# Preparation of the expert-sorted row buffer at the start of the expert phase

A Trainium2 kernel in raw Bass, reviewed for correctness before it was run.

## The reference

~~~python
import numpy as np
import jax
import jax.numpy as jnp
def _softmax(x, axis=-1):
    return jax.nn.softmax(x, axis=axis)
def _gelu(x):
    return jax.nn.gelu(x, approximate=True)
def _silu(x):
    return jax.nn.silu(x)
def _sigmoid(x):
    return jax.nn.sigmoid(x)
def _layernorm(x, axis=-1, eps=1e-05):
    m = jnp.mean(x, axis=axis, keepdims=True)
    v = jnp.var(x, axis=axis, keepdims=True)
    return (x - m) / jnp.sqrt(v + eps)
def _scatter_add(tgt, idx, src, axis=0):
    return tgt.at[idx].add(src)
def _segment_sum(src, seg, n):
    return jax.ops.segment_sum(src, seg, n)
kernel_name = 'mk_flamingo_gated_d1_seqx_r8_b656b7'
def setup_inputs(seed: int=0):
    np.random.seed(seed)
    _w = jnp.asarray
    def _rec_inputs():
        import jax
        import jax.numpy as jnp
        _rk = jax.random.key(seed)
        x = -0.000125 + 0.9999 * jax.random.normal(jax.random.fold_in(_rk, 1), (32, 100, 256), jnp.float32)
        _lenS = 100 - jax.random.randint(jax.random.fold_in(_rk, 7), (32,), 0, max(1, 100 // 4) + 1, jnp.int32)
        _lenS2 = 1444 - jax.random.randint(jax.random.fold_in(_rk, 8), (32,), 0, max(1, 1444 // 4) + 1, jnp.int32)
        _ctx_2048P = jax.random.normal(jax.random.fold_in(_rk, 11), (32, 16, 256), jnp.float32)
        _ctx_2048c = jax.random.dirichlet(jax.random.fold_in(_rk, 511), 0.3 * jnp.ones((16,), jnp.float32), (32, 1444))
        _ctx_2048t = jnp.einsum('bsk,bkd->bsd', _ctx_2048c, _ctx_2048P)
        _ctx_2048t = _ctx_2048t * jax.lax.rsqrt(jnp.mean(jnp.square(_ctx_2048t)) + 1e-12) * 0.953939
        ctx_2048 = 4.13588e-05 + 0.999923 * (_ctx_2048t + 0.3 * jax.random.normal(jax.random.fold_in(_rk, 611), (32, 1444, 256), jnp.float32))
        _g = jax.random.normal(jax.random.fold_in(_rk, 9001), (2, 1), jnp.float32)
        _g = jnp.sign(_g) * jnp.maximum(jnp.abs(_g), 1.0) + (_g == 0) * 1.0
        g_xattn = _g[0]
        g_ffn = _g[1]
        return (x, ctx_2048, g_xattn, g_ffn)
    x, ctx_2048, g_xattn, g_ffn = _rec_inputs()
    def _L0_xattn_setup():
        import jax, jax.numpy as jnp
        import numpy as np
        D_MODEL = 256
        NUM_HEADS = 16
        HEAD_DIM = D_MODEL // NUM_HEADS
        key = jax.random.key(seed)
        ks = jax.random.split(key, 10)
        B, S, T = (4, 512, 128)
        s = 1.0 / np.sqrt(D_MODEL)
        inp = {'query': jax.random.normal(ks[0], (B, S, D_MODEL), jnp.float32), 'key_value': jax.random.normal(ks[1], (B, T, D_MODEL), jnp.float32), 'Wq': jax.random.normal(ks[2], (D_MODEL, D_MODEL), jnp.float32) * s, 'bq': jnp.zeros((D_MODEL,), jnp.float32), 'Wk': jax.random.normal(ks[3], (D_MODEL, D_MODEL), jnp.float32) * s, 'bk': jnp.zeros((D_MODEL,), jnp.float32), 'Wv': jax.random.normal(ks[4], (D_MODEL, D_MODEL), jnp.float32) * s, 'bv': jnp.zeros((D_MODEL,), jnp.float32), 'Wo': jax.random.normal(ks[5], (D_MODEL, D_MODEL), jnp.float32) * s, 'bo': jnp.zeros((D_MODEL,), jnp.float32)}
        return inp
    _L0_xattn_all = _L0_xattn_setup()
    _L0_xattn_in = {k: v for k, v in _L0_xattn_all.items() if k in ('Wq', 'bq', 'Wk', 'bk', 'Wv', 'bv', 'Wo', 'bo')}
    del _L0_xattn_all
    def _L0_ffn_setup():
        import jax, jax.numpy as jnp
        import numpy as np
        E, K = (12, 3)
        B, S, H, I = (2, 256, 256, 640)
        def _forward(x, Wr, br, w1, b1, w2, b2, Wp1, bp1, Wp2, bp2):
            logits = jnp.einsum('bsh,he->bse', x, Wr) + br
            probs = jax.nn.softmax(logits, axis=-1)
            top_vals, top_idx = jax.lax.top_k(probs, K)
            ew = jax.nn.softmax(top_vals, axis=-1)
            out = jnp.zeros_like(x)
            for e in range(E):
                sel = top_idx == e
                mask = sel.any(axis=-1)
                cnt = sel.sum()
                w_e = jnp.sum(jnp.where(sel, ew, 0.0)) / jnp.maximum(cnt, 1).astype(ew.dtype)
                h = jax.nn.relu(jnp.einsum('bsh,hi->bsi', x, w1[e]) + b1[e])
                h = jnp.einsum('bsi,ih->bsh', h, w2[e]) + b2[e]
                out = out + mask[..., None].astype(x.dtype) * (w_e * h)
            pooled = out.mean(axis=1)
            phi = jax.nn.sigmoid(jax.nn.relu(pooled @ Wp1 + bp1) @ Wp2 + bp2)
            phi_mask = (phi > 0.7).astype(out.dtype)[:, :, None]
            return out * (1.0 - phi_mask * 0.8)
        key = jax.random.key(seed)
        ks = jax.random.split(key, 8)
        sH = np.float32(1.0 / np.sqrt(H))
        sI = np.float32(1.0 / np.sqrt(I))
        sH2 = np.float32(1.0 / np.sqrt(H // 2))
        return {'hidden_states': jax.random.normal(ks[0], (B, S, H), jnp.float32), 'Wr': jax.random.normal(ks[1], (H, E), jnp.float32) * sH, 'br': jnp.zeros((E,), jnp.float32), 'w1': jax.random.normal(ks[2], (E, H, I), jnp.float32) * sH, 'b1': jnp.zeros((E, I), jnp.float32), 'w2': jax.random.normal(ks[3], (E, I, H), jnp.float32) * sI, 'b2': jnp.zeros((E, H), jnp.float32), 'Wp1': jax.random.normal(ks[4], (H, H // 2), jnp.float32) * sH, 'bp1': jnp.zeros((H // 2,), jnp.float32), 'Wp2': jax.random.normal(ks[5], (H // 2, 1), jnp.float32) * sH2, 'bp2': jnp.zeros((1,), jnp.float32)}
    _L0_ffn_all = _L0_ffn_setup()
    _L0_ffn_in = {k: v for k, v in _L0_ffn_all.items() if k in ('Wr', 'br', 'w1', 'b1', 'w2', 'b2', 'Wp1', 'bp1', 'Wp2', 'bp2')}
    del _L0_ffn_all
    return {'x': x, 'ctx_2048': ctx_2048, 'g_xattn': g_xattn, 'g_ffn': g_ffn, 'L0_xattn_Wq': _L0_xattn_in['Wq'], 'L0_xattn_bq': _L0_xattn_in['bq'], 'L0_xattn_Wk': _L0_xattn_in['Wk'], 'L0_xattn_bk': _L0_xattn_in['bk'], 'L0_xattn_Wv': _L0_xattn_in['Wv'], 'L0_xattn_bv': _L0_xattn_in['bv'], 'L0_xattn_Wo': _L0_xattn_in['Wo'], 'L0_xattn_bo': _L0_xattn_in['bo'], 'L0_ffn_Wr': _L0_ffn_in['Wr'], 'L0_ffn_br': _L0_ffn_in['br'], 'L0_ffn_w1': _L0_ffn_in['w1'], 'L0_ffn_b1': _L0_ffn_in['b1'], 'L0_ffn_w2': _L0_ffn_in['w2'], 'L0_ffn_b2': _L0_ffn_in['b2'], 'L0_ffn_Wp1': _L0_ffn_in['Wp1'], 'L0_ffn_bp1': _L0_ffn_in['bp1'], 'L0_ffn_Wp2': _L0_ffn_in['Wp2'], 'L0_ffn_bp2': _L0_ffn_in['bp2']}
def reference(x, ctx_2048, g_xattn, g_ffn, L0_xattn_Wq, L0_xattn_bq, L0_xattn_Wk, L0_xattn_bk, L0_xattn_Wv, L0_xattn_bv, L0_xattn_Wo, L0_xattn_bo, L0_ffn_Wr, L0_ffn_br, L0_ffn_w1, L0_ffn_b1, L0_ffn_w2, L0_ffn_b2, L0_ffn_Wp1, L0_ffn_bp1, L0_ffn_Wp2, L0_ffn_bp2):
    import jax
    import jax.numpy as jnp
    def _L0_xattn_ref(query, key_value, Wq, bq, Wk, bk, Wv, bv, Wo, bo):
        import jax, jax.numpy as jnp
        import numpy as np
        D_MODEL = 256
        NUM_HEADS = 16
        HEAD_DIM = D_MODEL // NUM_HEADS
        B, S, _ = query.shape
        T = key_value.shape[1]
        Q = query @ Wq.T + bq
        K = key_value @ Wk.T + bk
        V = key_value @ Wv.T + bv
        Q = Q.reshape(B, S, NUM_HEADS, HEAD_DIM).transpose(0, 2, 1, 3)
        K = K.reshape(B, T, NUM_HEADS, HEAD_DIM).transpose(0, 2, 1, 3)
        V = V.reshape(B, T, NUM_HEADS, HEAD_DIM).transpose(0, 2, 1, 3)
        scale = 1.0 / np.sqrt(HEAD_DIM).astype(np.float32)
        scores = jnp.einsum('bhsd,bhtd->bhst', Q, K) * scale
        attn = jax.nn.softmax(scores, axis=-1)
        ctx = jnp.einsum('bhst,bhtd->bhsd', attn, V)
        ctx = ctx.transpose(0, 2, 1, 3).reshape(B, S, D_MODEL)
        return ctx @ Wo.T + bo
    def _L0_ffn_ref(hidden_states, Wr, br, w1, b1, w2, b2, Wp1, bp1, Wp2, bp2):
        import jax, jax.numpy as jnp
        import numpy as np
        E, K = (12, 3)
        B, S, H, I = (2, 256, 256, 640)
        def _forward(x, Wr, br, w1, b1, w2, b2, Wp1, bp1, Wp2, bp2):
            logits = jnp.einsum('bsh,he->bse', x, Wr) + br
            probs = jax.nn.softmax(logits, axis=-1)
            top_vals, top_idx = jax.lax.top_k(probs, K)
            ew = jax.nn.softmax(top_vals, axis=-1)
            out = jnp.zeros_like(x)
            for e in range(E):
                sel = top_idx == e
                mask = sel.any(axis=-1)
                cnt = sel.sum()
                w_e = jnp.sum(jnp.where(sel, ew, 0.0)) / jnp.maximum(cnt, 1).astype(ew.dtype)
                h = jax.nn.relu(jnp.einsum('bsh,hi->bsi', x, w1[e]) + b1[e])
                h = jnp.einsum('bsi,ih->bsh', h, w2[e]) + b2[e]
                out = out + mask[..., None].astype(x.dtype) * (w_e * h)
            pooled = out.mean(axis=1)
            phi = jax.nn.sigmoid(jax.nn.relu(pooled @ Wp1 + bp1) @ Wp2 + bp2)
            phi_mask = (phi > 0.7).astype(out.dtype)[:, :, None]
            return out * (1.0 - phi_mask * 0.8)
        return _forward(hidden_states, Wr, br, w1, b1, w2, b2, Wp1, bp1, Wp2, bp2)
    x = x + jnp.tanh(g_xattn[0]) * _L0_xattn_ref(_layernorm(x, axis=-1), ctx_2048, L0_xattn_Wq, L0_xattn_bq, L0_xattn_Wk, L0_xattn_bk, L0_xattn_Wv, L0_xattn_bv, L0_xattn_Wo, L0_xattn_bo)
    x = x + jnp.tanh(g_ffn[0]) * _L0_ffn_ref(_layernorm(x, axis=-1), L0_ffn_Wr, L0_ffn_br, L0_ffn_w1, L0_ffn_b1, L0_ffn_w2, L0_ffn_b2, L0_ffn_Wp1, L0_ffn_bp1, L0_ffn_Wp2, L0_ffn_bp2)
    return x
_drawn_inputs = setup_inputs
def setup_inputs(seed=0):
    import zlib
    import numpy as np
    out = dict(_drawn_inputs(seed))
    spreads = {'L0_xattn_bq': (0.0, 0.1),
     'L0_xattn_bk': (0.0, 0.1),
     'L0_xattn_bv': (0.0, 0.1),
     'L0_xattn_bo': (0.0, 0.1),
     'L0_ffn_br': (0.0, 0.1),
     'L0_ffn_b1': (0.0, 0.1),
     'L0_ffn_b2': (0.0, 0.1),
     'L0_ffn_bp1': (0.0, 0.1)}
    factors = {}
    for name, (base, spread) in spreads.items():
        noise = np.random.default_rng([zlib.crc32(name.encode()), seed]).standard_normal(out[name].shape)
        drawn = base * np.exp(spread * noise) if base else spread * noise
        out[name] = jnp.asarray(drawn.astype(out[name].dtype))
    for name, factor in factors.items():
        out[name] = (out[name] * factor).astype(out[name].dtype)
    return out
~~~

## The kernel before

This version passed the check below.

Parts that the change does not touch are left out, as marked.

~~~python
import concourse.bass as bass
from concourse import mybir
from contextlib import ExitStack
F32 = mybir.dt.float32
F32R = mybir.dt.float32r
I32 = mybir.dt.int32
U32 = mybir.dt.uint32
ALU = mybir.AluOpType
ACT = mybir.ActivationFunctionType
AX = mybir.AxisListType
B, SQ, D, T = 32, 100, 256, 1444
NH, HD = 16, 16
KD = D // 128
NT = (T + 127) // 128
TW = [min(128, T - 128 * i) for i in range(NT)]
TPC = 4
NC = NT // TPC
CW = [sum(TW[TPC * j:TPC * j + TPC]) for j in range(NC)]
NP = NH // 2
UH = 4
MAXES = NC * NH
VW = HD + 1
SCALE = 1.0 / float(HD) ** 0.5
EPS = 1e-5
NE, TOPK, FF = 12, 3, 640
FM = FF // 128
RT = 256
TILES = (B * SQ * TOPK + NE * (RT - 1)) // RT
REGION = B * SQ + RT
XW = D + NE + 1
SLOTS = B * SQ
NCMP = (B * SQ + RT - 1) // RT
AT_XQ, AT_MAX, AT_NEG, AT_SCORE, AT_PV, AT_POST = -5, 6, 18, 20, 21, 33
FIRST, LAST = AT_XQ - 3, NT * (B - 1) + AT_POST + 13
PROBS = 10
SMALL = {AT_XQ: "xq", AT_XQ + 1: "qt", AT_NEG: "nm", AT_POST: "ut", AT_POST + 1: "at", AT_POST + 2: "o",
         AT_POST + 4: "xt", AT_POST + 5: "lg", AT_POST + 9: "px"}
CONST_SLOT = 3
# ... lines 39 to 46 left out
SMALL_NO = {job: n for n, job in enumerate(job for g in range(FIRST, LAST) for job in small_jobs(g))}
# ... lines 48 to 50 left out
def program(nc, x, ctxT, g_xattn, g_ffn, wqT, bq, wkT, bk, wvT, bv, woT, bo, wr, br,
            w1, b1, w2, b2, wp1, bp1, wp2, bp2, out):
    xs = nc.dram_tensor("rows_by_expert", [NE * REGION, XW], F32, kind="Internal").ap()
    ys = nc.dram_tensor("results_by_token", [1 + SLOTS + TILES * RT, D], F32, kind="Internal").ap()
    x1s = nc.dram_tensor("after_attention", [B, SQ, D], F32, kind="Internal").ap()
    qd = nc.dram_tensor("queries", [2, 32, 2 * KD, 4, SQ], F32, kind="Internal").ap()
    with ExitStack() as ctx:
        counts = ctx.enter_context(nc.sbuf_tensor("counts", [SQ, 2 * NE], F32))
        attention(nc, x, ctxT, g_xattn, wqT, bq, wkT, bk, wvT, bv, woT, bo, wr, br,
                  xs, x1s, qd, counts)
        experts(nc, xs, ys, x1s, counts, g_ffn, w1, b1, w2, b2, wp1, bp1, wp2, bp2, out)
def attention(nc, x, ctxT, g_xattn, wqT, bq, wkT, bk, wvT, bv, woT, bo, wr, br,
              xs, x1s, qd, counts):
    with ExitStack() as ctx:
        def sb(name, shape, dt=F32):
            return ctx.enter_context(nc.sbuf_tensor(name, shape, dt))
        def pb(name, shape):
            return ctx.enter_context(nc.psum_tensor(name, shape, F32))
        def sem(name):
            return ctx.enter_context(nc.semaphore(name))
# ... lines 71 to 91 left out
        eps = sb("eps", [SQ, 1])
        zero = sb("zero_col", [128, 1])
        ctx_raw = sb("ctx_raw", [128, KD, 128 * TPC])
        ctx_hi = sb("ctx_hi", [128, 2, KD, 128 * TPC], F32R)
# ... lines 96 to 200 left out
        N_WEIGHTS, N_CONST, ROW = 9, 8 + NE + TOPK, 76
# ... lines 202 to 204 left out
        def _(sp):
# ... lines 206 to 222 left out
            for g in range(FIRST, LAST):
# ... lines 224 to 240 left out
                if g == -1:
                    sp.wait_ge(const_ready, N_CONST)
                    for p in range(2):
                        row = k_stack[p][96:97, :, :].rearrange("p j t -> p (j t)").bitcast(F32)
                        for i in range(2):
                            sp.dma_start(row[:, ROW * ROW * i:ROW * ROW * (i + 1)],
                                         ones[0:ROW, 0:ROW]).then_inc(ones_rows, 16)
                b = batch_at(g, AT_XQ + 3)
# ... lines 249 to 285 left out
        def _(pool):
            pool.memset(zero[:], 0.0).then_inc(const_ready, 1)
            pool.memset(ident[:], 0.0).then_inc(pool_setup, 1)
            pool.wait_ge(pool_setup, 1)
# ... lines 290 to 294 left out
            def constants():
# ... lines 296 to 303 left out
                for e in range(NE):
                    pool.memset(base[:, e:e + 1], float(e * REGION)).then_inc(const_ready, 1)
                for k in range(TOPK):
                    pool.memset(kth[:, k, :], float(k)).then_inc(const_ready, 1)
# ... lines 308 to 311 left out
            def split(c):
# ... lines 313 to 316 left out
                pool.tensor_tensor(ctx_hi[a], ctx_raw[:, :, 0:CW[j]],
                                   zero[:].unsqueeze(2).broadcast_to([128, KD, CW[j]]),
                                   ALU.add).then_inc(ctx_hi_ready, 1)
                wait(pool, ctx_hi_ready, c + 1)
# ... lines 321 to 328 left out
            for g in range(FIRST, LAST):
# ... lines 330 to 349 left out
                if b is not None:
                    wait(pool, row_ready, b + 1)
                    pool.tensor_tensor(counts[:], counts[:], chosen[:], ALU.add).then_inc(counted, 1)
                    for k in range(TOPK):
                        pool.indirect_dma_start(
                            out=xs, out_offset=bass.IndirectOffsetOnAxis(ap=row_of[:, k:k + 1], axis=0),
                            in_=x_row[:], in_offset=None).then_inc(scattered, 16)
            pool.wait_ge(counted, B + 1)
# ... lines 358 to 781 left out
                if kind == "lg":
                    for k in range(KD):
                        ins = pe.matmul(bank[0:SQ, 0:NE], xnT[:, k, :], wr_sb[:, k, :],
                                        start=(k == 0), stop=(k == KD - 1))
                if kind == "px":
                    wait(pe, chosen_ready, b + 1)
                    wait(pe, counted, b + 1)
                    if b == 0:
                        pe.wait_ge(const_ready, N_CONST)
                    pe.matmul(bank[0:SQ, 0:NE], tri[:], chosen[:, 0:NE], start=True, stop=False)
                    ins = pe.matmul(bank[0:SQ, 0:NE], ones[:], counts[:, 0:NE], start=False, stop=True)
                ins.then_inc(small_done, 1)
            for g in range(FIRST, LAST):
                scores(g, 0)
                maxes(g, 0)
                values(g, 0)
                for kind, b in small_jobs(g):
                    if kind == "nm":
                        small_job(kind, b)
                scores(g, 1)
                maxes(g, 1)
                keys_of(g)
                times_v(g)
                scores(g, 2)
                maxes(g, 2)
                values(g, 1)
                scores(g, 3)
                maxes(g, 3)
                for kind, b in small_jobs(g):
                    if kind != "nm":
                        small_job(kind, b)
def experts(nc, xs, ys, x1s, counts, g_ffn, w1, b1, w2, b2, wp1, bp1, wp2, bp2, out):
    with ExitStack() as ctx:
        def sb(name, shape, dt=F32):
            return ctx.enter_context(nc.sbuf_tensor(name, shape, dt))
        def pb(name, shape):
            return ctx.enter_context(nc.psum_tensor(name, shape, F32))
        def sem(name):
            return ctx.enter_context(nc.semaphore(name))
        RB, AHEAD, OUT = RT // 128, 4, 3
        COPIES, PARTS, TPP = 1, 5, B * SQ // 128
        ident = sb("ident2", [128, 128])
        ones = sb("ones2", [SQ, 128])
        tile_no_i = sb("tile_no_i", [128, TILES], I32)
        tile_no = sb("tile_no", [128, TILES])
        full_i = sb("full_i", [128, NCMP], I32)
        full = sb("full", [128, NCMP])
        first_i = sb("first_i", [128, NE], I32)
        first = sb("first", [128, NE])
        zero = sb("zero", [128, RB, XW])
        spare_i = sb("spare_i", [128, TILES * RB], I32)
        spare = sb("spare", [128, TILES * RB])
        wexp = sb("wexp", [128, NE + 1])
        totals = sb("totals", [128, 2 * NE])
        tmp = sb("tmp", [128, NE])
        more = sb("more", [128, NE, NCMP])
        ntiles = sb("ntiles", [128, NE])
        ends = sb("ends", [128, NE])
        zeros_e = sb("zeros_e", [128, NE])
        past = sb("past", [128, TILES, NE])
        skipped = sb("skipped", [128, TILES, NE])
        t_exp = sb("t_exp", [128, TILES])
        t_before = sb("t_before", [128, TILES])
        t_valid = sb("t_valid", [128, TILES])
        t_row = sb("t_row", [128, TILES])
        pad = sb("pad", [128, NE])
        table = sb("table", [128, 3 * TILES + NE], I32)
        x_t = [sb(f"x_t{p}", [128, RB, XW]) for p in range(AHEAD)]
        w1_raw = [sb(f"w1_raw{p}", [128, KD, FF]) for p in range(2)]
        w2_raw = [sb(f"w2_raw{p}", [128, FM, D]) for p in range(2)]
        b1_c = [sb(f"b1_c{p}", [128, FM]) for p in range(2)]
        b2_b = [sb(f"b2_b{p}", [128, D]) for p in range(2)]
        xT = sb("xT", [128, KD, RT])
        hid = [sb(f"hid{p}", [128, FM, RT]) for p in range(2)]
        y_t = [sb(f"y_t{p}", [128, RB, D]) for p in range(OUT)]
        b2_w = [sb(f"b2_w{p}", [128, D]) for p in range(2)]
        no_slot = sb("no_slot", [128, RB])
        slot = [sb(f"slot{p}", [128, RB], U32) for p in range(AHEAD)]
        x1 = sb("x1_all", [128, TPP, D])
        res = [sb(f"res{k}", [128, TPP, D]) for k in range(COPIES)]
        part_sum = sb("part_sum", [128, PARTS, D])
        of_batch = sb("of_batch", [128, B])
        to_rows = sb("to_rows", [B, 128])
        wp1_sb = sb("wp1_sb", [128, KD, 128])
        bp1_c = sb("bp1_c", [128, 1])
        wp2_c = sb("wp2_c", [128, 1])
        bp2_c = sb("bp2_c", [B, 1])
        gate_raw = sb("gate2_raw", [128, 1])
        gate = sb("gate2", [128, 1])
        pooled = sb("pooled", [128, KD, B])
        hidden = sb("hidden", [128, B])
        phi = sb("phi", [B, 5])
        factor = sb("factor", [128, 1])
        xT_ps = pb("xT_ps", [128, KD * RT])
        h_ps = [pb(f"h_ps{c}", [128, 512]) for c in range(FM)]
        y_ps = [pb(f"y_ps{r}", [128, 512]) for r in range(RB)]
        consts = sem("consts")
        own = sem("own2")
        totals_done = sem("totals_done")
        table_ready = sem("table_ready")
        cleared = sem("cleared")
        x_in = [sem(f"x_in{p}") for p in range(AHEAD)]
        w1_in = [sem(f"w1_in{p}") for p in range(2)]
        w2_in = [sem(f"w2_in{p}") for p in range(2)]
        b1_in = [sem(f"b1_in{p}") for p in range(2)]
        b2_in = [sem(f"b2_in{p}") for p in range(2)]
        xT_done = sem("xT_done")
        xT_ready = sem("xT_ready")
        h_done = sem("h_done")
        h_relu = sem("h_relu")
        slot_ready = sem("slot_ready")
        no_slot_ready = sem("no_slot_ready")
        b2_w_ready = sem("b2_w_ready")
        y_done = sem("y_done")
        y_read = sem("y_read")
        y_stored = [sem(f"y_stored{p}") for p in range(OUT)]
        always = sem("always2")
        own_pool = sem("own_pool")
        masks = sem("masks")
        res_cleared = sem("res_cleared")
        loaded = sem("loaded3")
        x1_in = sem("x1_in")
        res_in = [sem(f"res_in{i}") for i in range(PARTS)]
        added = sem("added")
        part_ready = sem("part_ready")
        pooled_done = sem("pooled_done")
        gate_done = sem("gate_done")
        pooled_ready = sem("pooled_ready")
        hidden_done = sem("hidden_done")
        hidden_ready = sem("hidden_ready")
        phi_done = sem("phi_done")
        phi_in = sem("phi_in")
        exp_ready = sem("exp_ready")
        phi_own = sem("phi_own")
        phi_ready = sem("phi_ready")
        factor_done = sem("factor_done")
        factor_ready = sem("factor_ready")
        final = sem("final")
        stored = sem("stored")
        pool_ps, mlp_ps, phi_ps, factor_ps = h_ps[0], h_ps[1], h_ps[2], h_ps[3]
        pieces = [slice(TPP // PARTS * i, TPP // PARTS * (i + 1)) for i in range(PARTS)]
        results = [ys[1 + B * SQ * k:1 + B * SQ * (k + 1), :].rearrange("(p i) d -> p i d", i=TPP)
                   for k in range(COPIES)]
        def turns(eng, turn):
            for t in range(TILES + 1):
                turn(t, t % 2, t // 2)
        def on(t):
            return 0 <= t < TILES
        def nth(s, par, d=0):
            return s + (par + d) // 2 + 1
        block = ctx.enter_context(nc.Block())
        @block.gpsimd
        def _(pool):
            pool.memset(ident[:], 0.0).then_inc(own, 1)
            pool.memset(zero[:], 0.0).then_inc(always, 1)
            pool.memset(ones[:], 1.0).then_inc(consts, 1)
            pool.memset(zeros_e[:], 0.0).then_inc(consts, 1)
            pool.iota(tile_no_i[:], pattern=[[1, TILES]], base=0, channel_multiplier=0).then_inc(consts, 1)
            pool.iota(full_i[:], pattern=[[RT, NCMP]], base=0, channel_multiplier=0).then_inc(consts, 1)
            pool.iota(first_i[:], pattern=[[REGION, NE]], base=0, channel_multiplier=0).then_inc(consts, 1)
            pool.iota(spare_i[:], pattern=[[128, TILES * RB]], base=1 + SLOTS,
                      channel_multiplier=1).then_inc(consts, 1)
            pool.wait_ge(own, 1)
            pool.affine_select(out=ident[:], in_=ident[:], compare_op=ALU.not_equal, fill=1.0, base=0,
                               pattern=[[-1, 128]], channel_multiplier=1).then_inc(consts, 1)
            pool.memset(of_batch[:], 1.0).then_inc(own_pool, 1)
            pool.memset(to_rows[:], 1.0).then_inc(own_pool, 1)
            pool.wait_ge(own_pool, 2)
            pool.affine_select(out=of_batch[:], in_=of_batch[:], compare_op=ALU.is_ge, fill=0.0, base=0,
                               pattern=[[-4, B]], channel_multiplier=1).then_inc(own_pool, 1)
            pool.wait_ge(own_pool, 3)
            pool.affine_select(out=of_batch[:], in_=of_batch[:], compare_op=ALU.is_ge, fill=0.0, base=3,
                               pattern=[[4, B]], channel_multiplier=-1).then_inc(masks, 1)
            pool.wait_ge(masks, 1)
            pool.affine_select(out=to_rows[:], in_=to_rows[:], compare_op=ALU.is_ge, fill=0.0, base=0,
                               pattern=[[1, 128]], channel_multiplier=-4).then_inc(own_pool, 1)
            pool.wait_ge(own_pool, 4)
            pool.affine_select(out=to_rows[:], in_=to_rows[:], compare_op=ALU.is_ge, fill=0.0, base=3,
                               pattern=[[-1, 128]], channel_multiplier=4).then_inc(masks, 1)
            def turn(t, par, s):
                if on(t - 1):
                    pool.wait_ge(always, 1)
                    if t == 1:
                        pool.wait_ge(res_cleared, 16)
                    if t > 1:
                        pool.wait_ge(y_stored[(t - 2) % OUT], 16 * RB * ((t - 2) // OUT + 1))
                    for r in range(RB):
                        pool.wait_ge(y_read, RB * (t - 1) + r + 1)
                        pool.indirect_dma_start(
                            out=ys, out_offset=bass.IndirectOffsetOnAxis(
                                ap=slot[(t - 1) % AHEAD][:, r:r + 1], axis=0),
                            in_=y_t[(t - 1) % OUT][:, r, :], in_offset=None,
                            compute_op=ALU.add).then_inc(y_stored[(t - 1) % OUT], 16)
            turns(pool, turn)
            for p in range(OUT):
                pool.wait_ge(y_stored[p], 16 * RB * len(range(p, TILES, OUT)))
        @block.sync
        def _(sp):
            sp.wait_ge(table_ready, 1)
            sp.wait_ge(always, 1)
            for e in range(NE):
                row = sp.value_load(table[0:1, 3 * TILES + e:3 * TILES + e + 1], min_val=0,
                                    max_val=NE * REGION - RT)
                sp.dma_start(xs[bass.ds(row, RT), :].rearrange("(r p) d -> p r d", p=128),
                             zero[:]).then_inc(cleared, 16)
            sp.wait_ge(cleared, 16 * NE)
            def load_rows(t):
                row = sp.value_load(table[0:1, bass.ds(t + TILES, 1)], min_val=0, max_val=NE * REGION - RT)
                wait(sp, xT_done, t - AHEAD + 1)
                wait(sp, slot_ready, t - AHEAD + 1)
                sp.wait_ge(always, 1)
                sp.dma_start(x_t[t % AHEAD][:], xs[bass.ds(row, RT), :].rearrange("(r p) d -> p r d", p=128)
                             ).then_inc(x_in[t % AHEAD], 16)
            def load_weights(t, par):
                expert = sp.value_load(table[0:1, bass.ds(t, 1)], min_val=0, max_val=NE - 1)
                wait(sp, h_done, FM * (t - 1))
                sp.wait_ge(always, 1)
                sp.dma_start(w1_raw[par][:], w1[expert]).then_inc(w1_in[par], 16)
                wait(sp, h_relu, FM * (t - 1))
                sp.wait_ge(always, 1)
                sp.dma_start(b1_c[par][:], b1[expert]).then_inc(b1_in[par], 16)
                wait(sp, y_done, RB * (t - 1))
                sp.wait_ge(always, 1)
                sp.dma_start(w2_raw[par][:], w2[expert]).then_inc(w2_in[par], 16)
            def turn(t, par, s):
                if on(t + AHEAD - 1):
                    load_rows(t + AHEAD - 1)
                if on(t + 2):
                    load_weights(t + 2, par)
            load_rows(0)
            load_weights(0, 0)
            load_rows(1)
            load_weights(1, 1)
            load_rows(2)
            sp.dma_start(wp1_sb[:], wp1).then_inc(loaded, 16)
            sp.dma_start(bp1_c[:], bp1).then_inc(loaded, 16)
            sp.dma_start(wp2_c[:], wp2).then_inc(loaded, 16)
            sp.dma_start(bp2_c[:], bp2.partition_broadcast(B)).then_inc(loaded, 16)
            sp.dma_start(gate_raw[:], g_ffn.partition_broadcast(128)).then_inc(loaded, 16)
            turns(sp, turn)
            for p in range(OUT):
                sp.wait_ge(y_stored[p], 16 * RB * len(range(p, TILES, OUT)))
            for i in range(PARTS):
                for k in range(COPIES):
                    sp.dma_start(res[k][:, pieces[i], :], results[k][:, pieces[i], :]).then_inc(res_in[i], 16)
            for i in range(PARTS):
                sp.wait_ge(final, i + 1)
                sp.dma_start(out.rearrange("b (q i) d -> (b q) i d", i=TPP)[:, pieces[i], :],
                             x1[:, pieces[i], :]).then_inc(stored, 16)
            sp.wait_ge(stored, 16 * PARTS)
        @block.scalar
        def _(act):
            def load_b2(t, par):
                expert = act.value_load(table[0:1, bass.ds(t, 1)], min_val=0, max_val=NE - 1)
                act.dma_start(b2_b[par][:], b2[expert].partition_broadcast(128)).then_inc(b2_in[par], 16)
            def x_copy(t):
                wait(act, h_done, FM * t)
                act.activation(xT[:].rearrange("p k t -> p (k t)"), xT_ps[:], ACT.Copy).then_inc(xT_ready, 1)
            act.wait_ge(always, 1)
            act.dma_start(results[0], zero[:, 0:1, 0:D].broadcast_to([128, TPP, D])).then_inc(res_cleared, 16)
            act.wait_ge(table_ready, 1)
            load_b2(0, 0)
            wait(act, xT_done, 1)
            x_copy(0)
            def turn(t, par, s):
                if on(t):
                    for c in range(FM):
                        wait(act, h_done, FM * t + c + 1)
                        if c == 0:
                            wait(act, b1_in[par], 16 * nth(s, par))
                            wait(act, y_done, RB * (t - 1))
                        act.activation(hid[par][:, c, :], h_ps[c][:, 0:RT], ACT.Relu,
                                       bias=b1_c[par][:, c:c + 1]).then_inc(h_relu, 1)
                if on(t + 1):
                    wait(act, xT_done, t + 2)
                    x_copy(t + 1)
                if on(t + 1):
                    wait(act, b2_w_ready, t)
                    load_b2(t + 1, 1 - par)
                if t == 8:
                    act.dma_start(x1[:], x1s.rearrange("b (q i) d -> (b q) i d", i=TPP)).then_inc(x1_in, 16)
            turns(act, turn)
            act.wait_ge(loaded, 16 * 5)
            act.activation(gate[:], gate_raw[:], ACT.Tanh).then_inc(gate_done, 1)
            act.wait_ge(pooled_done, 1)
            act.activation(pooled[:].rearrange("p k b -> p (k b)"), pool_ps[:, 0:KD * B], ACT.Copy,
                           scale=1.0 / SQ).then_inc(pooled_ready, 1)
            act.wait_ge(hidden_done, 1)
            act.activation(hidden[:], mlp_ps[:, 0:B], ACT.Relu, bias=bp1_c[:]).then_inc(hidden_ready, 1)
            act.wait_ge(phi_done, 1)
            act.activation(phi[:, 3:4], phi_ps[0:B, 0:1], ACT.Identity, bias=bp2_c[:]).then_inc(phi_in, 1)
            act.wait_ge(phi_in, 1)
            act.activation(phi[:, 0:1], phi[:, 3:4], ACT.Exp, scale=-1.0).then_inc(exp_ready, 1)
        @block.vector
        def _(dve):
            n_own = [1]
            def link(ins):
                n_own[0] += 1
                ins.then_inc(own, 1)
                dve.wait_ge(own, n_own[0])
            def wide(ap, shape, axis):
                return ap.unsqueeze(axis).broadcast_to(shape)
            dve.wait_ge(own, 1)
            dve.wait_ge(consts, 7)
            link(dve.tensor_copy(tile_no[:], tile_no_i[:]))
            link(dve.tensor_copy(full[:], full_i[:]))
            link(dve.tensor_copy(first[:], first_i[:]))
            link(dve.tensor_copy(spare[:], spare_i[:]))
            dve.wait_ge(totals_done, 1)
            link(dve.tensor_copy(totals[:], y_ps[0][:, 0:2 * NE]))
            link(dve.tensor_scalar(tmp[:], totals[:, 0:NE], 1.0, None, ALU.max))
            link(dve.reciprocal(tmp[:], tmp[:]))
            link(dve.memset(wexp[:, NE:NE + 1], 0.0))
            link(dve.tensor_tensor(wexp[:, 0:NE], totals[:, NE:2 * NE], tmp[:], ALU.mult))
            link(dve.tensor_tensor(more[:], wide(totals[:, 0:NE], [128, NE, NCMP], 2),
                                   wide(full[:], [128, NE, NCMP], 1), ALU.is_gt))
            link(dve.tensor_reduce(ntiles[:], more[:], AX.X, ALU.add))
            link(dve.tensor_tensor_scan(ends[:], ntiles[:], zeros_e[:], 0.0, ALU.add, ALU.add))
            link(dve.tensor_tensor(past[:], wide(ends[:], [128, TILES, NE], 1),
                                   wide(tile_no[:], [128, TILES, NE], 2), ALU.is_le))
            link(dve.tensor_tensor(skipped[:], past[:], wide(ntiles[:], [128, TILES, NE], 1), ALU.mult))
            link(dve.tensor_reduce(t_exp[:], past[:], AX.X, ALU.add))
            link(dve.tensor_reduce(t_before[:], skipped[:], AX.X, ALU.add))
            link(dve.tensor_scalar(t_valid[:], t_exp[:], float(NE) - 0.5, float(RT), ALU.is_lt, ALU.mult))
            link(dve.tensor_copy(table[:, 2 * TILES:3 * TILES], t_exp[:]))
            link(dve.tensor_scalar(t_exp[:], t_exp[:], float(NE - 1), None, ALU.min))
            link(dve.tensor_tensor(t_row[:], tile_no[:], t_before[:], ALU.subtract))
            link(dve.tensor_tensor(t_row[:], t_row[:], t_valid[:], ALU.mult))
            link(dve.scalar_tensor_tensor(t_row[:], t_exp[:], float(REGION), t_row[:], ALU.mult, ALU.add))
            link(dve.tensor_tensor(pad[:], first[:], totals[:, 0:NE], ALU.add))
            link(dve.tensor_copy(table[:, 0:TILES], t_exp[:]))
            link(dve.tensor_copy(table[:, TILES:2 * TILES], t_row[:]))
            dve.tensor_copy(table[:, 3 * TILES:], pad[:]).then_inc(table_ready, 1)
            def places(t):
                column = dve.value_load(table[0:1, bass.ds(t + 2 * TILES, 1)], min_val=0, max_val=NE)
                wait(dve, x_in[t % AHEAD], 16 * (t // AHEAD + 1))
                wait(dve, slot_ready, t)
                of_rows = x_t[t % AHEAD][:, :, bass.ds(column + D, 1)].rearrange("p r o -> p (r o)")
                dve.scalar_tensor_tensor(no_slot[:], of_rows, 0.0, spare[:, bass.ds(t * RB, RB)],
                                         ALU.is_equal, ALU.mult).then_inc(no_slot_ready, 1)
                wait(dve, no_slot_ready, t + 1)
                if t >= AHEAD:
                    dve.wait_ge(y_stored[(t - AHEAD) % OUT], 16 * RB * ((t - AHEAD) // OUT + 1))
                dve.tensor_tensor(slot[t % AHEAD][:], no_slot[:], of_rows, ALU.add).then_inc(slot_ready, 1)
            places(0)
            def turn(t, par, s):
                if on(t + 1):
                    places(t + 1)
                if on(t - 1):
                    expert = dve.value_load(table[0:1, bass.ds(t - 1 + 2 * TILES, 1)], min_val=0, max_val=NE)
                    weight = wexp[:, bass.ds(expert, 1)]
                    wait(dve, b2_in[1 - par], 16 * nth(s, par, -1))
                    wait(dve, y_read, RB * (t - 2))
                    dve.tensor_scalar(b2_w[1 - par][:], b2_b[1 - par][:], weight, None, ALU.mult).then_inc(b2_w_ready, 1)
                    wait(dve, b2_w_ready, t)
                    if t - 1 >= OUT:
                        dve.wait_ge(y_stored[(t - 1) % OUT], 16 * RB * ((t - 1) // OUT))
                    for r in range(RB):
                        wait(dve, y_done, RB * (t - 1) + r + 1)
                        dve.scalar_tensor_tensor(y_t[(t - 1) % OUT][:, r, :], y_ps[r][:, 0:D], weight, b2_w[1 - par][:],
                                                 ALU.mult, ALU.add).then_inc(y_read, 1)
            turns(dve, turn)
            for i in range(PARTS):
                dve.wait_ge(res_in[i], 16 * COPIES)
                dve.tensor_reduce(part_sum[:, i, :], res[0][:, pieces[i], :].rearrange("p i d -> p d i"), AX.X,
                                  ALU.add).then_inc(part_ready, 1)
            dve.wait_ge(exp_ready, 1)
            dve.tensor_scalar(phi[:, 1:2], phi[:, 0:1], 1.0, None, ALU.add).then_inc(phi_own, 1)
            dve.wait_ge(phi_own, 1)
            dve.reciprocal(phi[:, 2:3], phi[:, 1:2]).then_inc(phi_own, 1)
            dve.wait_ge(phi_own, 2)
            dve.tensor_scalar(phi[:, 1:2], phi[:, 2:3], 0.7, None, ALU.is_gt).then_inc(phi_own, 1)
            dve.wait_ge(phi_own, 3)
            dve.tensor_scalar(phi[:, 4:5], phi[:, 1:2], -0.8, 1.0, ALU.mult, ALU.add).then_inc(phi_ready, 1)
            dve.wait_ge(factor_done, 1)
            dve.wait_ge(gate_done, 1)
            dve.tensor_scalar(factor[:], factor_ps[:, 0:1], gate[:], None, ALU.mult).then_inc(factor_ready, 1)
            dve.wait_ge(factor_ready, 1)
            dve.wait_ge(x1_in, 16)
            for i in range(PARTS):
                dve.scalar_tensor_tensor(x1[:, pieces[i], :], res[0][:, pieces[i], :], factor[:], x1[:, pieces[i], :],
                                         ALU.mult, ALU.add).then_inc(final, 1)
        @block.tensor
        def _(pe):
            pe.wait_ge(consts, 7)
            pe.matmul(y_ps[0][:, 0:2 * NE], ones[:], counts[:], start=True, stop=True).then_inc(totals_done, 1)
            def transpose_x(t):
                wait(pe, x_in[t % AHEAD], 16 * (t // AHEAD + 1))
                wait(pe, xT_ready, t)
                for k in range(KD):
                    for r in range(RB):
                        ins = pe.transpose(xT_ps[:, k * RT + 128 * r:k * RT + 128 * r + 128],
                                           x_t[t % AHEAD][:, r, 128 * k:128 * k + 128], ident[:])
                ins.then_inc(xT_done, 1)
            transpose_x(0)
            def turn(t, par, s):
                if on(t):
                    wait(pe, w1_in[par], 16 * nth(s, par))
                    wait(pe, xT_ready, t + 1)
                    for c in range(FM):
                        wait(pe, h_relu, FM * (t - 1) + c + 1)
                        for k in range(KD):
                            ins = pe.matmul(h_ps[c][:, 0:RT], w1_raw[par][:, k, 128 * c:128 * c + 128], xT[:, k, :],
                                            start=(k == 0), stop=(k == KD - 1))
                        ins.then_inc(h_done, 1)
                if on(t + 1):
# ... lines 1188 to 1217 left out
def kernel(**inputs):
# ... lines 1219 to 1243 left out
    args = [nc.dram_tensor(k, v.shape, F32, kind="ExternalInput").ap() for k, v in arrays.items()]
    names = [k[3:] for k in arrays]
    out = nc.dram_tensor("out", [B, SQ, D], F32, kind="ExternalOutput").ap()
# ... lines 1247 to 1250 left out
~~~

## The change

The expert phase reads its tokens from `xs`, the DRAM buffer into which the attention phase scatters one row per token and chosen expert. This version starts loading rows and weights as soon as the tile table is ready. It drops twelve register-addressed DMAs and a full completion wait from the head of the sync queue, so the first expert tile should begin sooner.

~~~diff
--- before.py
+++ after.py
@@ -978,14 +978,8 @@
         @block.sync
         def _(sp):
             sp.wait_ge(table_ready, 1)
             sp.wait_ge(always, 1)
-            for e in range(NE):
-                row = sp.value_load(table[0:1, 3 * TILES + e:3 * TILES + e + 1], min_val=0,
-                                    max_val=NE * REGION - RT)
-                sp.dma_start(xs[bass.ds(row, RT), :].rearrange("(r p) d -> p r d", p=128),
-                             zero[:]).then_inc(cleared, 16)
-            sp.wait_ge(cleared, 16 * NE)
             def load_rows(t):
                 row = sp.value_load(table[0:1, bass.ds(t + TILES, 1)], min_val=0, max_val=NE * REGION - RT)
                 wait(sp, xT_done, t - AHEAD + 1)
                 wait(sp, slot_ready, t - AHEAD + 1)
~~~

## The check

The check is the build for the chip, then a run in the instruction-level simulator with its race detector on. The run must end, and the outputs must be finite and agree with the reference within bounds. The ways it can end:

A. it passes
B. a data race: two accesses to the same memory (SBUF, PSUM or DRAM) that nothing orders, a PSUM bank conflict among them
C. a semaphore race: a wait that different increments can meet, or an increment or clear that is not ordered with a wait and can change what the wait sees
D. deadlock or hang: instructions wait on each other for ever, whether the build finds the cycle, the simulator stops, or the run times out
E. NaN or inf turns up in an output or on the way
F. wrong values: finite, but they differ from the reference by more than the check allows
G. a read of memory that was never written or still holds another tile's data, or an access out of bounds
H. the build refuses the kernel: no space, an operand or instruction that the hardware rules do not allow, or a check of the builder such as low-precision accumulation
I. the chip stops the program with an error

## The review, before the run

The change removes twelve DMAs, one per expert. Each wrote RT = 256 zero rows into `xs` from the row after that expert's last token. The address came from `pad = first + totals`, stored in `table[:, 3 * TILES:]`. The main question is who else writes those rows.

**Rows of `xs` (least trusted).** `xs` is an Internal DRAM tensor of 12 × 3456 rows. The only other writer visible is the scatter in attention, `out=xs, out_offset=...row_of[:, k:k + 1]`, which writes 32 × 100 × 3 = 9600 rows. `load_rows` always fetches whole tiles: `xs[bass.ds(row, RT), :]`.

9600 / 256 = 37.5, so the expert counts cannot all be multiples of 256. At least one tile must therefore include rows past its expert's count. With about 800 rows per expert, a typical fourth tile holds about 32 tokens and 224 unwritten rows. `load_rows(3)` would be the first such load. No remaining line writes those rows, and the simulator gives never-written memory NaN.

**Where the NaN goes.**
- `transpose_x` feeds all 128 rows of a block to `pe.transpose(...)`, so `xT_ps` holds NaN at least in the pad columns. If the transpose is evaluated as a product with `ident`, NaN × 0 also spoils the real tokens of that block.
- The `ACT.Copy` carries it to `xT`, and the expert matmuls carry it to `h_ps`, `hid`, `y_ps` and `y_t`. A zero weight does not help, since 0 × NaN is NaN.
- In `places`, `of_rows` is NaN. `ALU.is_equal` against 0.0 is false, so `no_slot` is 0 instead of the spare row. `slot = no_slot + of_rows` is then NaN converted to U32.
- A conversion to 0 sends every pad row to `ys[0]`. The two scatters of a tile, r = 0 and r = 1, have no completion wait between them and would then share that row. Any other conversion may leave the tensor.

The zero rows thus had two jobs: finite operands, and a zero slot column that selects a distinct `spare` row.

**Evidence the other way.** The earlier version accumulates into spare rows of `ys` with `compute_op=ALU.add`. `results[0]` is cleared only for rows 1 to 3200, so those adds already read unwritten DRAM and the run passed. Either DMA results are not tested for NaN, or Internal DRAM happens to start at zero. In the second case this version would pass. The spare rows are never read back, but the pad rows of `xs` are read by PE and VectorE, so the first reading gives no protection here.

**Ordering.** `cleared` was incremented and waited on only by sync. Its removal drops no edge from the attention scatter to the loads; both versions rely on attention's completion and on `table_ready`. No new race appears before the NaN. Reuse of `x_t` still waits for `xT_done` and `slot_ready` at t − AHEAD + 1.

**Counts.** `cleared` now has neither increments nor waits. `x_in`, `w1_in`, `w2_in`, `b1_in` and `loaded` (5 × 16) are unchanged. `y_stored` still gets 16 × RB per tile. No wait lost its producer, so no hang.

**Table and bounds.** `table_ready` still guards the `value_load` calls of sync and ScalarE. Row starts are multiples of 256 inside a region of 3456 and a count is at most 3200, so loads stay in bounds. The pad column of the table is computed but unused, which is harmless.

**Other uses of `zero`.** ScalarE still waits on `always` before it copies from `zero` into `results[0]`, and `res_cleared` still guards the first scatter.

**Build.** Only code was removed. No shape, dtype or allocation changes.

The likely first symptom is NaN out of the tile with the first partial block. A simulator that reports the unwritten read itself, or the bad slot index, would name it differently.

A 0.14, B 0.05, C 0.01, D 0.01, E 0.53, F 0.04, G 0.20, H 0.01, I 0.01.

Forecast: E

## The result

The version produced NaN or inf.

~~~text
NonfiniteError: rows_by_expert has 43578 nan elements, 63.28125%
~~~

## Why

**The fault.** The change deletes the only shown lines that wrote the rows after each expert's last token in `xs`: the loop over `NE` with its `sp.dma_start(xs[bass.ds(row, RT), :]...` from `zero[:]`, and `sp.wait_ge(cleared, 16 * NE)`. The readers still fetch whole tiles of RT = 256 rows: `xs[bass.ds(row, RT), :]` in `load_rows`. The other shown writer, the indirect scatter in attention, writes one row per token and chosen expert, 32 × 100 × 3 = 9600 rows in all. Since 9600 / 256 = 37.5, at least one expert's count is not a multiple of 256, and that expert's last tile runs past its written rows.

**The message.** `rows_by_expert` is the DRAM name of `xs`. A row has XW = 256 + 12 + 1 = 269 elements. The message gives 43578 NaN elements as 63.28125%, so the tested access had 68864 elements, which is 256 × 269: one tile load, not the whole tensor of 12 × 3456 rows. The NaN elements are 43578 / 269 = 162 whole rows, and 162 / 256 is exactly 0.6328125. So 94 rows of that tile had been written and 162 had not. This is the shape of a tile whose expert has a count of 94 modulo 256.

**Order of events.** Attention scatters the rows. VectorE builds the table and raises `table_ready`. Sync passes its two waits and issues the tile loads. A load that reaches past an expert's rows reads memory that was never written, which the simulator holds as NaN. The error names the DRAM tensor, so the check objected to the load's source; the transpose, the matmuls and the slot arithmetic need not have run on those rows.

**The repair.** Put the six deleted lines back. That gives the version before, which passed; no other repair was run.

- The loop gives every tail finite contents. It writes 256 rows from `first + totals`, while no tile reads more than 256 rows past its expert's last token. It stays in the region, because a count is at most 3200 and REGION is 3456.
- Zeros also serve `places`. There `ALU.is_equal` against 0.0 picks a spare row of `ys` for each padding row. Padding that is finite but nonzero in the slot column should quiet this check, yet by the code it would send results to wrong rows, so the zero value is a cure and not only a silencer.
- `sp.wait_ge(cleared, 16 * NE)` is needed with the loop. It holds the loads until all twelve DMAs have landed, 16 × 12 = 192.

The waits on `table_ready` and `always`, the `res_cleared` fill of `ys` and the tile semaphores have nothing to do with the fault.

**Not settled.** The message does not say which expert or tile it was. It does not show what the later engines would have done with the NaN. Nor does it explain why the accumulating DMAs onto rows of `ys` that no shown line writes passed in the version before.

## On a chip

It could do harm on a chip. Padding rows would hold whatever was in that DRAM, and a nonzero value in the slot column becomes a row index in `places`, so the accumulating scatter could add a stray result to a real token's row; if the memory happened to be zero, nothing would go wrong. This rests on the code; nothing shown says what such DRAM holds on a chip, and no chip run is shown.

## The review in hindsight

The forecast E was right. The deciding step was to set the rows written against the rows read: "9600 / 256 = 37.5, so the expert counts cannot all be multiples of 256." It also saw both jobs of the zero rows, finite operands and the choice of spare row.

One step was weaker. From the accumulating adds onto unwritten rows of `ys` it inferred "Either DMA results are not tested for NaN, or Internal DRAM happens to start at zero." Neither holds for this load: its source in `rows_by_expert` was found to be NaN. The inference carried the behaviour of an indirect accumulating scatter over to a plain load. Its second case was the review's stated way to a pass, which it gave 0.14; the review expected the first symptom to be "NaN out of the tile with the first partial block".

The statement that `load_rows(3)` would be the first such load rests on taking the mean count of 800 rows for each expert; the message does not give the tile.

## What to carry to other kernels

When a change removes a fill or clear, list every later read of that buffer and compare the rows read with the rows the remaining writers cover. Where fixed-size tiles are loaded whole over groups of variable size, check what has been written in the tail; here the value mattered too, because a zero slot marked a padding row. When a checker reports a count and a percentage, divide out the access size and the row width: here that gave one 256-row load with 162 unwritten rows. A pass on one kind of DMA does not show that another kind goes unchecked.
